# Graph network: three SAGE layers, then two relational layers with residual norms

A Trainium2 kernel in raw Bass, and a series of changes to it. Each change is traced through the code, then its result is given.

The edges are cut into chunks of 128, and DVE and PE first build a list of (chunk, node tile) steps in blocks of 512, kept in `src_steps`, `rel_steps`, `dst_steps` and `tile_words`. For each of five layers Pool gathers source rows into the eight-slot `ring`, PE multiplies each slot by a one-hot matrix, and DVE adds the result into one tile of `acc`. After a SAGE layer ACT scales the sums by the reciprocal of the degree, PE transposes and multiplies them, DVE adds the right-hand term, and SP stores the rows, those of the first two layers for the next gather; the third SAGE layer also adds the residual, normalises, and forms the relation products of the next table. Pool zeroes each tile of `acc` once ACT has taken it. Counting semaphores such as `summed`, `accumulated`, `cleared`, `tile_turned`, `tile_kept` and `rel_stored` carry all order between the engines, and PSUM slots and relation products are placed by bank.

## The inputs

The reference program's inputs, by name, type and shape:

~~~text
x: float32 [3125, 256]
src: int32 [50000]
dst: int32 [50000]
edge_type_8: int32 [50000]
L0_gnn_W1l: float32 [256, 256]
L0_gnn_b1l: float32 [256]
L0_gnn_W1r: float32 [256, 256]
L0_gnn_W2l: float32 [256, 256]
L0_gnn_b2l: float32 [256]
L0_gnn_W2r: float32 [256, 256]
L0_gnn_W3l: float32 [256, 256]
L0_gnn_b3l: float32 [256]
L0_gnn_W3r: float32 [256, 256]
L1_gnn_W0: float32 [8, 256, 256]
L1_gnn_b0: float32 [256]
L1_gnn_W1: float32 [8, 256, 256]
L1_gnn_b1: float32 [256]
~~~

## The kernel

This version passes the check below.

~~~python
from contextlib import ExitStack
import concourse.bass as bass
from concourse import mybir
P = 128
EPS = 1e-5
def build(nc, x, src, dst, edge_type, sage_w, sage_b, rel_w, rel_b, out, n_edges, n_rel):
    fp32, i32, u32 = mybir.dt.float32, mybir.dt.int32, mybir.dt.uint32
    bf16, u16 = mybir.dt.bfloat16, mybir.dt.uint16
    ALU, ACT, AX = mybir.AluOpType, mybir.ActivationFunctionType, mybir.AxisListType
    n_pad, D = x.shape
    TILES = n_pad // P
    CHUNKS = src.shape[0] // P
    DK = D // P
    CG = -(-CHUNKS // P)
    LAST = CHUNKS - (CG - 1) * P
    BLOCK = 512
    MAX_STEPS = CHUNKS * TILES
    MAX_BLOCKS = -(-MAX_STEPS // BLOCK)
    CAP = MAX_BLOCKS * BLOCK
    G = 8
    HALF = G // 2
    MAX_GROUPS = -(-MAX_STEPS // G)
    PACK, BITS = 4, 5
    assert TILES <= 1 << BITS and PACK * BITS <= 24
    U = 5
    assert TILES % U == 0
    ITER = TILES // U
    SAGE = len(sage_w)
    LAYERS = SAGE + len(rel_w)
    QR = 2
    QN = n_rel // QR
    RH = n_rel // 2
    DW = D + 1
    ctx = ExitStack()
    with ctx:
        def sb(name, shape, dt):
            return ctx.enter_context(nc.sbuf_tensor(name, shape, dt))
        def sem(name):
            return ctx.enter_context(nc.semaphore(name))
        h_dram = [nc.dram_tensor(f"h{n}_rows", (n_pad, D), fp32).ap() for n in range(SAGE - 1)]
        x1_dram = nc.dram_tensor("x1_rows", (n_pad, D), fp32).ap()
        rel_dram = [nc.dram_tensor(f"rel{n}_rows", (n_rel, n_pad, D), fp32).ap() for n in range(LAYERS - SAGE)]
        sources = [x, *h_dram] + [r.rearrange("r n d -> (r n) d") for r in rel_dram]
        acc = sb("acc", [P, TILES, DW], fp32)
        right = sb("right", [P, TILES, D], fp32)
        src_steps = sb("src_steps", [P, CAP], u16)
        rel_steps = sb("rel_steps", [P, CAP], u16)
        dst_steps = sb("dst_steps", [P, CAP], bf16)
        tile_words = sb("tile_words", [1, CAP // PACK], i32)
        ring = sb("ring", [P, G, DW], fp32)
        onehot = sb("onehot", [P, G, P], fp32)
        idx = sb("idx", [P, G], u32)
        w_sage = sb("w_sage", [P, SAGE, 2, DK, D], fp32)
        bias_sage = sb("bias_sage", [P, SAGE, D], fp32)
        bias_rel = sb("bias_rel", [P, LAYERS - SAGE, D], fp32)
        ident = sb("ident", [P, P], fp32)
        ones = sb("ones", [P, P], fp32)
        before = sb("before", [P, P], fp32)
        iota = sb("iota", [P, BLOCK], fp32)
        zeros = sb("zeros", [P, DW], fp32)
        rdeg = sb("rdeg", [P, TILES], fp32)
        counts = sb("counts", [1, 2], i32)
        small = sb("small", [P, 64], fp32)
        small_i = sb("small_i", [P, 2 * CG + 2], i32)
        stats = sb("stats", [P, U, 6], fp32)
        mv = sb("mv", [P, U, 2], fp32)
        rstd = sb("rstd", [P, U], fp32)
        late = sb("late", [P, (DK + 1) * n_rel * D], fp32)
        w_rel = late[:, 0:DK * n_rel * D].rearrange("p (k r d) -> p k r d", k=DK, r=n_rel)
        rel_out = late[:, DK * n_rel * D:(DK + 1) * n_rel * D].rearrange("p (h r d) -> p h r d", h=2, r=RH)
        rows = late[:, 0:4 * CG * P].rearrange("p (k g e) -> p k g e", k=4, g=CG)
        select = late[:, 4 * CG * P:8 * CG * P].rearrange("p (g s) -> p g s", g=CG)
        raw = late[:, 8 * CG * P:11 * CG * P].bitcast(i32).rearrange("p (k g e) -> p k g e", k=3, g=CG)
        assert BLOCK == CG * P and 11 * CG * P <= (DK + 1) * n_rel * D
        entry = sb("entry", [P, U, D], fp32)
        meanT = sb("meanT", [P, U, D], fp32)
        h_new = sb("h_new", [P, U, D], fp32)
        x_res = sb("x_res", [P, U, D], fp32)
        turned = sb("turned", [P, U, D], fp32)
        tile_row = onehot[:, 0:BLOCK // P, :].rearrange("p a b -> p (a b)")
        step_row = onehot[:, BLOCK // P:2 * BLOCK // P, :].rearrange("p a b -> p (a b)")
        ps = ctx.enter_context(nc.psum_tensor("ps", [P, 8, 512], fp32))
        ps_meanT = ps_y = ps_turned = ps_right = ps[:, 0:U, 0:D]
        rel_bank = [*range(U, 8), 0][:QN]
        ps_scan = ps[:, 5, 0:2 * CG]
        first_tile, tiles_of, start, end, base_less, totals = (
            small[:, n * CG:(n + 1) * CG] for n in range(6))
        total, block_base, least, most = small[:, 6 * CG:6 * CG + 1], small[:, 6 * CG + 1:6 * CG + 2], \
            small[:, 7 * CG:8 * CG], small[:, 8 * CG:9 * CG]
        in_use = small[:, 9 * CG:10 * CG]
        raw_cleared = sem("raw_cleared")
        edges_loaded = sem("edges_loaded")
        sage_w_loaded, bias_loaded = sem("sage_w_loaded"), sem("bias_loaded")
        rel_w_loaded = [sem(f"rel_w_loaded{n}") for n in range(LAYERS - SAGE)]
        dve_link = sem("dve_link")
        constants = sem("constants")
        dst_ready, dst_masked = sem("dst_ready"), sem("dst_masked")
        spans_ready, scanned = sem("spans_ready"), sem("scanned")
        counts_ready = sem("counts_ready")
        selected, listed = sem("selected"), sem("listed")
        block_link = sem("block_link")
        idx_ready = [sem(f"idx_ready{n}") for n in range(LAYERS)]
        landed = [[sem(f"landed{n}_{j}") for j in range(G)] for n in range(LAYERS)]
        onehot_ready = [sem(f"onehot_ready{n}") for n in range(LAYERS)]
        summed = [sem(f"summed{n}") for n in range(LAYERS)]
        accumulated = [sem(f"accumulated{n}") for n in range(LAYERS)]
        cleared = sem("cleared")
        deg_ready = sem("deg_ready")
        averaged, mean_turned, mean_kept = sem("averaged"), sem("mean_turned"), sem("mean_kept")
        y_ready, biased, h_ready = sem("y_ready"), sem("biased"), sem("h_ready")
        h_stored = [sem(f"h_stored_{u}") for u in range(U)]
        x_loaded = [sem(f"x_loaded_{u}") for u in range(U)]
        copied = sem("copied")
        tile_turned, tile_kept = sem("tile_turned"), sem("tile_kept")
        right_ready, right_kept = sem("right_ready"), sem("right_kept")
        rel_ready = sem("rel_ready")
        rel_biased = sem("rel_biased")
        rel_relu = sem("rel_relu")
        rel_stored = [sem(f"rel_stored_{h}") for h in range(2)]
        res_loaded = [sem(f"res_loaded_{u}") for u in range(U)]
        var_ready = [sem(f"var_ready{n}") for n in range(2)]
        std_ready = [sem(f"std_ready{n}") for n in range(2)]
        norm_link = [sem(f"norm_link{n}") for n in range(2)]
        normed = sem("normed")
        slots_freed, stats_taken = sem("slots_freed"), sem("stats_taken")
        res_added, last_added = sem("res_added"), sem("last_added")
        out_stored = [sem(f"out_stored{u}") for u in range(U)]
        block = ctx.enter_context(nc.Block())
        def node_rows(dram, t):
            return dram[bass.ds(t * P, P), :]
        def load_groups(eng):
            eng.wait_ge(counts_ready, 1)
            return eng.value_load(counts[0:1, 0:1], min_val=2, max_val=MAX_GROUPS)
        def load_blocks(eng):
            eng.wait_ge(counts_ready, 1)
            return eng.value_load(counts[0:1, 1:2], min_val=1, max_val=MAX_BLOCKS)
        def peeled(eng, n, body):
            body(0, True)
            with eng.Fori(1, n) as i:
                body(i, False)
        @block.sync
        def _(sp):
            sp.wait_ge(raw_cleared, 1)
            for k, e in enumerate((dst, src, edge_type)):
                full = (CG - 1) * P * P
                sp.dma_start(raw[:, k, 0:CG - 1, :],
                             e[0:full].rearrange("(g p e) -> p g e", g=CG - 1, p=P)).then_inc(edges_loaded, 16)
                sp.dma_start(raw[0:LAST, k, CG - 1, :],
                             e[full:full + LAST * P].rearrange("(p e) -> p e", p=LAST)).then_inc(edges_loaded, 16)
            for n, ws in enumerate(sage_w):
                for m, w in enumerate(ws):
                    sp.dma_start(w_sage[:, n, m, :, :],
                                 w.rearrange("(k p) o -> p k o", p=P)).then_inc(sage_w_loaded, 16)
            for n, b in enumerate(sage_b):
                sp.dma_start(bias_sage[:, n, :], b.partition_broadcast(P)).then_inc(bias_loaded, 16)
            for n, b in enumerate(rel_b):
                sp.dma_start(bias_rel[:, n, :], b.partition_broadcast(P)).then_inc(bias_loaded, 16)
            def load_rel_w(n):
                for k in range(DK):
                    sp.dma_start(w_rel[:, k, :, :],
                                 rel_w[n][:, k * P:(k + 1) * P, :].rearrange("r p o -> p r o")).then_inc(rel_w_loaded[n], 16)
            def load_x(i, first):
                for u in range(U):
                    if not first:
                        sp.wait_ge(tile_turned, (i - 1) * U + u + 1)
                    sp.dma_start(entry[:, u, :], node_rows(x, i * U + u)).then_inc(x_loaded[u], 16)
            peeled(sp, ITER, load_x)
            sp.wait_ge(counts_ready, 2)
            load_rel_w(0)
            def store_rels(n, i):
                for u in range(U):
                    t = i * U + u
                    for h in range(2):
                        sp.wait_ge(rel_relu, (n * TILES + t) * QN + (h + 1) * QN // 2)
                        sp.dma_start(rel_dram[n][RH * h:RH * (h + 1), bass.ds(t * P, P), :].rearrange("r p d -> p r d"),
                                     rel_out[:, h, :, :]).then_inc(rel_stored[h], 16)
            for n in range(SAGE):
                target = h_dram[n] if n < SAGE - 1 else x1_dram
                def store(i, first, n=n, target=target):
                    for u in range(U):
                        if n == SAGE - 1:
                            if not first:
                                sp.wait_ge(h_ready, n * TILES + (i - 1) * U + u + 1)
                            sp.dma_start(x_res[:, u, :], node_rows(x, i * U + u)).then_inc(res_loaded[u], 16)
                    for u in range(U):
                        sp.wait_ge(h_ready, n * TILES + i * U + u + 1)
                        sp.dma_start(node_rows(target, i * U + u), h_new[:, u, :]).then_inc(h_stored[u], 16)
                    if n == SAGE - 1:
                        store_rels(0, i)
                peeled(sp, ITER, store)
            for n in range(1, LAYERS - SAGE):
                sp.wait_ge(rel_ready, n * QN * TILES)
                load_rel_w(n)
                with sp.Fori(0, ITER) as i:
                    store_rels(n, i)
            for u in range(U):
                sp.wait_ge(h_stored[u], 16 * ITER * SAGE)
            def last(i, first):
                for u in range(U):
                    if not first:
                        sp.wait_ge(normed, (i - 1) * U + u + 1)
                    sp.dma_start(x_res[:, u, :], node_rows(x1_dram, i * U + u)).then_inc(res_loaded[u], 16)
                for u in range(U):
                    sp.wait_ge(normed, i * U + u + 1)
                    sp.dma_start(node_rows(out, i * U + u), h_new[:, u, :]).then_inc(out_stored[u], 16)
            peeled(sp, ITER, last)
            for u in range(U):
                sp.wait_ge(out_stored[u], 16 * ITER)
        @block.gpsimd
        def _(pool):
            pool.memset(raw[:, :, CG - 1, :], 0).then_inc(raw_cleared, 1)
            pool.iota(iota[:, :], pattern=[[1, BLOCK]], base=0, channel_multiplier=0,
                      allow_small_or_imprecise_dtypes=True).then_inc(constants, 1)
            pool.memset(ones[:, :], 1.0).then_inc(constants, 1)
            pool.memset(zeros[:, :], 0.0).then_inc(constants, 1)
            pool.memset(ring[:, :, D:DW], 1.0).then_inc(constants, 1)
            pool.memset(acc[:, :, :], 0.0).then_inc(cleared, 1)
            pool.wait_ge(constants, 3)
            pool.affine_select(out=ident[:, :], in_=zeros[:, 0:P], compare_op=ALU.not_equal, fill=1.0,
                               base=0, pattern=[[-1, P]], channel_multiplier=1).then_inc(constants, 1)
            pool.affine_select(out=before[:, :], in_=ones[:, :], compare_op=ALU.is_gt, fill=0.0,
                               base=0, pattern=[[1, P]], channel_multiplier=-1).then_inc(constants, 1)
            pool.affine_select(out=in_use, in_=ones[:, 0:CG], compare_op=ALU.is_ge, fill=0.0,
                               base=CHUNKS - 1, pattern=[[-P, CG]], channel_multiplier=-1).then_inc(constants, 1)
            pool.wait_ge(dst_ready, 1)
            pool.affine_select(out=rows[:, 0, :, :], in_=rows[:, 0, :, :], compare_op=ALU.is_ge,
                               fill=-float(1 << 14), base=n_edges - 1, pattern=[[-P * P, CG], [-1, P]],
                               channel_multiplier=-P).then_inc(dst_masked, 1)
            def clear_tiles(gate, base):
                with pool.Fori(0, TILES) as t:
                    pool.wait_ge(gate, base + t + 1)
                    pool.tensor_copy(acc[:, bass.ds(t, 1), :].rearrange("p a d -> p (a d)"),
                                     zeros[:, :]).then_inc(cleared, 1)
            def gathers(n):
                def group(g, first):
                    for j in range(G):
                        if j % HALF == 0:
                            pool.wait_ge(idx_ready[n], 2 * g + j // HALF + 1)
                        if not first:
                            pool.wait_ge(summed[n], (g - 1) * G + j + 1)
                            pool.sem_inc(slots_freed, 1)
                        pool.indirect_dma_start(
                            out=ring[:, j, 0:D], out_offset=None, in_=sources[n],
                            in_offset=bass.IndirectOffsetOnAxis(ap=idx[:, j:j + 1], axis=0),
                        ).then_inc(landed[n][j], 16)
                peeled(pool, groups, group)
            groups = load_groups(pool)
            for n in range(LAYERS):
                if 0 < n < SAGE:
                    for u in range(U):
                        pool.wait_ge(h_stored[u], 16 * ITER * n)
                elif n >= SAGE:
                    for h in range(2):
                        pool.wait_ge(rel_stored[h], 16 * TILES * (n + 1 - SAGE))
                gathers(n)
                if n < SAGE:
                    clear_tiles(averaged, n * TILES)
                elif n < LAYERS - 1:
                    clear_tiles(copied, 0)
        @block.scalar
        def _(act):
            def keep_turned(p, i, first):
                for u in range(U):
                    t = p * TILES + i * U + u
                    act.wait_ge(tile_turned, t + 1)
                    if p <= SAGE - 1:
                        if p > 0 or not first:
                            act.wait_ge(right_ready, t - U + 1)
                    elif p > SAGE or not first:
                        act.wait_ge(rel_ready, QN * (t - SAGE * TILES - U + 1))
                    act.activation(turned[:, u, :], ps_turned[:, u, :], ACT.Copy).then_inc(tile_kept, 1)
            def indices(n):
                steps = src_steps if n < SAGE else rel_steps
                def group(g, first):
                    for h in range(2):
                        if not first:
                            act.wait_ge(summed[n], (g - 1) * G + (h + 1) * HALF)
                        act.activation(idx[:, h * HALF:(h + 1) * HALF],
                                       steps[:, bass.ds(g * G + h * HALF, HALF)],
                                       ACT.Copy).then_inc(idx_ready[n], 1)
                peeled(act, groups, group)
            def sage_tail(n):
                act.wait_ge(accumulated[n], groups * G)
                if n == 0:
                    act.wait_ge(deg_ready, 1)
                def body(i, first):
                    for u in range(U):
                        t = i * U + u
                        if not first:
                            act.wait_ge(mean_turned, n * TILES + t - U + 1)
                        act.activation(entry[:, u, :], acc[:, bass.ds(t, 1), 0:D].rearrange("p a d -> p (a d)"),
                                       ACT.Copy, scale=rdeg[:, bass.ds(t, 1)]).then_inc(averaged, 1)
                    if n < SAGE - 1:
                        for u in range(U):
                            act.wait_ge(biased, n * TILES + i * U + u + 1)
                            act.activation(h_new[:, u, :], h_new[:, u, :], ACT.Relu).then_inc(h_ready, 1)
                    else:
                        act.wait_ge(var_ready[0], i + 1)
                        act.activation(rstd[:, :], rstd[:, :], ACT.Sqrt).then_inc(std_ready[0], 1)
                    keep_turned(n + 1, i, first)
                    if n == SAGE - 1:
                        rel_relus(0, i)
                peeled(act, ITER, body)
            def rel_relus(n, i):
                for u in range(U):
                    t = n * TILES + i * U + u
                    for q in range(QN):
                        act.wait_ge(rel_biased, t * QN + q + 1)
                        part = rel_out[:, q * QR // RH, q * QR % RH:q * QR % RH + QR, :]
                        act.activation(part, part, ACT.Relu).then_inc(rel_relu, 1)
            def second_table():
                act.wait_ge(accumulated[SAGE], groups * G)
                def body(i, first):
                    for u in range(U):
                        t = i * U + u
                        if not first:
                            act.wait_ge(tile_turned, (SAGE + 1) * TILES + t - U + 1)
                        act.activation(entry[:, u, :], acc[:, bass.ds(t, 1), 0:D].rearrange("p a d -> p (a d)"),
                                       ACT.Copy).then_inc(copied, 1)
                    keep_turned(SAGE + 1, i, first)
                    rel_relus(1, i)
                peeled(act, ITER, body)
            peeled(act, ITER, lambda i, first: keep_turned(0, i, first))
            groups = load_groups(act)
            act.wait_ge(counts_ready, 2)
            for n in range(LAYERS):
                indices(n)
                if n < SAGE:
                    sage_tail(n)
                elif n == SAGE:
                    second_table()
            with act.Fori(0, ITER) as i:
                act.wait_ge(var_ready[1], i + 1)
                act.activation(rstd[:, :], rstd[:, :], ACT.Sqrt).then_inc(std_ready[1], 1)
        @block.tensor
        def _(pe):
            def turn(slots, target, u):
                for d in range(DK):
                    last = pe.transpose(target[:, u, d * P:(d + 1) * P], slots[:, u, d * P:(d + 1) * P], ident[:, :])
                return last
            def multiply(target, slots, u, w):
                for d in range(DK):
                    last = pe.matmul(target, slots[:, u, d * P:(d + 1) * P], w[d], start=(d == 0), stop=(d == DK - 1))
                return last
            def rights(p, i):
                for u in range(U):
                    t = p * TILES + i * U + u
                    pe.wait_ge(tile_kept, t + 1)
                    multiply(ps_right[:, u, :], turned, u,
                             [w_sage[:, p, 1, d, :] for d in range(DK)]).then_inc(right_ready, 1)
            def rel_products(n, i, first):
                for u in range(U):
                    t = i * U + u
                    pe.wait_ge(tile_kept, (SAGE + n) * TILES + t + 1)
                    for q in range(QN):
                        if not first or u > 0:
                            pe.wait_ge(rel_biased, (n * TILES + t - 1) * QN + q + 1)
                        multiply(ps[:, rel_bank[q], :], turned, u,
                                 [w_rel[:, d, q * QR:(q + 1) * QR, :].rearrange("p r o -> p (r o)")
                                  for d in range(DK)]).then_inc(rel_ready, 1)
            def sums(n):
                def group(g, first):
                    pe.wait_ge(onehot_ready[n], g + 1)
                    for j in range(G):
                        if not first:
                            pe.wait_ge(accumulated[n], (g - 1) * G + j + 1)
                        pe.wait_ge(landed[n][j], 16 * (g + 1))
                        pe.matmul(ps[:, j, 0:DW], onehot[:, j, :], ring[:, j, :],
                                  start=True, stop=True).then_inc(summed[n], 1)
                peeled(pe, groups, group)
            def sage_tail(n):
                pe.wait_ge(accumulated[n], groups * G)
                def body(i, first):
                    for u in range(U):
                        t = i * U + u
                        pe.wait_ge(averaged, n * TILES + t + 1)
                        if not first:
                            if n < SAGE - 1:
                                pe.wait_ge(right_kept, (n + 1) * TILES + t - U + 1)
                            elif u in rel_bank:
                                pe.wait_ge(rel_biased, i * U * QN)
                        turn(entry, ps_meanT, u).then_inc(mean_turned, 1)
                    for u in range(U):
                        t = i * U + u
                        pe.wait_ge(mean_kept, n * TILES + t + 1)
                        multiply(ps_y[:, u, :], meanT, u,
                                 [w_sage[:, n, 0, d, :] for d in range(DK)]).then_inc(y_ready, 1)
                    for u in range(U):
                        t = i * U + u
                        pe.wait_ge(h_ready, n * TILES + t + 1)
                        turn(h_new, ps_turned, u).then_inc(tile_turned, 1)
                    if n < SAGE - 1:
                        rights(n + 1, i)
                    else:
                        rel_products(0, i, first)
                peeled(pe, ITER, body)
            def second_table():
                pe.wait_ge(accumulated[SAGE], groups * G)
                pe.wait_ge(rel_w_loaded[1], 16 * DK)
                def body(i, first):
                    for u in range(U):
                        t = i * U + u
                        pe.wait_ge(copied, t + 1)
                        if not first and u in rel_bank:
                            pe.wait_ge(rel_biased, (TILES + i * U) * QN)
                        turn(entry, ps_turned, u).then_inc(tile_turned, 1)
                    rel_products(1, i, first)
                peeled(pe, ITER, body)
            pe.wait_ge(constants, 7)
            pe.wait_ge(spans_ready, 1)
            pe.matmul(ps_scan[:, 0:CG], before[:, :], tiles_of, start=True, stop=True)
            pe.matmul(ps_scan[:, CG:2 * CG], ones[:, :], tiles_of, start=True, stop=True).then_inc(scanned, 1)
            blocks = load_blocks(pe)
            with pe.Fori(0, blocks) as b:
                pe.wait_ge(selected, b + 1)
                for k in range(4):
                    for g in range(CG):
                        last = pe.matmul(ps[:, k, :], rows[:, k, g, :], select[:, g, :],
                                         start=(g == 0), stop=(g == CG - 1))
                last.then_inc(listed, 1)
            pe.wait_ge(sage_w_loaded, 16 * 2 * SAGE)
            pe.wait_ge(counts_ready, 2)
            def x_pass(i, first):
                for u in range(U):
                    t = i * U + u
                    pe.wait_ge(x_loaded[u], 16 * (i + 1))
                    if not first:
                        pe.wait_ge(right_kept, t - U + 1)
                    turn(entry, ps_turned, u).then_inc(tile_turned, 1)
                rights(0, i)
            peeled(pe, ITER, x_pass)
            groups = load_groups(pe)
            for n in range(LAYERS):
                if n <= SAGE - 1:
                    pe.wait_ge(right_kept, (n + 1) * TILES)
                else:
                    pe.wait_ge(rel_biased, (n + 1 - SAGE) * QN * TILES)
                sums(n)
                if n == SAGE - 1:
                    pe.wait_ge(rel_w_loaded[0], 16 * DK)
                if n < SAGE:
                    sage_tail(n)
                elif n == SAGE:
                    second_table()
        @block.vector
        def _(dve):
            linked = [0]
            def link(ins):
                linked[0] += 1
                ins.then_inc(dve_link, 1)
                dve.wait_ge(dve_link, linked[0])
            dve.wait_ge(edges_loaded, 16 * 6)
            dve.tensor_copy(rows[:, 0, :, :], raw[:, 0, :, :]).then_inc(dst_ready, 1)
            dve.tensor_copy(rows[:, 1, :, :], raw[:, 1, :, :])
            link(dve.tensor_reduce(least, raw[:, 0, :, :], axis=AX.X, op=ALU.min))
            link(dve.tensor_reduce(most, raw[:, 0, :, :], axis=AX.X, op=ALU.max))
            link(dve.scalar_tensor_tensor(rows[:, 2, :, :], raw[:, 2, :, :], float(n_pad), rows[:, 1, :, :],
                                          op0=ALU.mult, op1=ALU.add))
            link(dve.tensor_copy(small_i[:, 0:2 * CG], small[:, 7 * CG:9 * CG]))
            link(dve.tensor_scalar(small_i[:, 0:2 * CG], small_i[:, 0:2 * CG], 7, None, op0=ALU.arith_shift_right))
            link(dve.tensor_copy(small[:, 7 * CG:9 * CG], small_i[:, 0:2 * CG]))
            link(dve.tensor_copy(first_tile, least))
            dve.wait_ge(constants, 7)
            link(dve.tensor_tensor(tiles_of, most, least, op=ALU.subtract))
            link(dve.tensor_scalar(tiles_of, tiles_of, 1.0, None, op0=ALU.add))
            link(dve.tensor_tensor(tiles_of, tiles_of, in_use, op=ALU.mult))
            dve.sem_inc(spans_ready, 1)
            dve.wait_ge(scanned, 1)
            link(dve.tensor_copy(totals, ps_scan[:, CG:2 * CG]))
            link(dve.tensor_copy(start, ps_scan[:, 0:CG]))
            for g in range(1, CG):
                for before_g in range(g):
                    link(dve.tensor_tensor(start[:, g:g + 1], start[:, g:g + 1], totals[:, before_g:before_g + 1],
                                           op=ALU.add))
            link(dve.tensor_tensor(end, start, tiles_of, op=ALU.add))
            link(dve.tensor_tensor(base_less, first_tile, start, op=ALU.subtract))
            link(dve.tensor_reduce(total, totals, axis=AX.X, op=ALU.add))
            for n, width in enumerate((G, BLOCK)):
                link(dve.tensor_scalar(small_i[:, 2 * CG + n:2 * CG + n + 1], total, float(width - 1), None, op0=ALU.add))
                link(dve.tensor_scalar(counts[0:1, n:n + 1], small_i[0:1, 2 * CG + n:2 * CG + n + 1],
                                       width.bit_length() - 1, None, op0=ALU.arith_shift_right))
            dve.sem_inc(counts_ready, 1)
            for g in range(CG):
                link(dve.tensor_scalar(rows[:, 3, g, :], ones[:, :], base_less[:, g:g + 1], None, op0=ALU.mult))
            link(dve.memset(block_base, 0.0))
            blocks = load_blocks(dve)
            dve.wait_ge(dst_masked, 1)
            LINKS = 2 * CG + 2 + 1 + (PACK - 1) + 3 + 3
            def list_block(b):
                at = [0]
                def chain(ins):
                    at[0] += 1
                    ins.then_inc(block_link, 1)
                    dve.wait_ge(block_link, b * LINKS + at[0])
                for g in range(CG):
                    chain(dve.tensor_scalar(tile_row, iota[:, :], start[:, g:g + 1], None, op0=ALU.is_ge))
                    chain(dve.scalar_tensor_tensor(select[:, g, :], iota[:, :], end[:, g:g + 1], tile_row,
                                                   op0=ALU.is_lt, op1=ALU.mult))
                dve.sem_inc(selected, 1)
                dve.wait_ge(listed, b + 1)
                chain(dve.scalar_tensor_tensor(tile_row, iota[:, :], block_base, ps[:, 3, :],
                                               op0=ALU.add, op1=ALU.add))
                chain(dve.tensor_scalar(tile_row, tile_row, float(TILES - 1), None, op0=ALU.min))
                chain(dve.scalar_tensor_tensor(dst_steps[:, bass.ds(b * BLOCK, BLOCK)], tile_row, -float(P),
                                               ps[:, 0, :], op0=ALU.mult, op1=ALU.add))
                quads = tile_row[0:1, :].rearrange("p (s k) -> p k s", k=PACK)
                words = step_row[0:1, 0:BLOCK // PACK]
                word = quads[:, PACK - 1, :]
                for k in reversed(range(PACK - 1)):
                    chain(dve.scalar_tensor_tensor(words, word, float(1 << BITS), quads[:, k, :],
                                                   op0=ALU.mult, op1=ALU.add))
                    word = words
                chain(dve.tensor_copy(tile_words[0:1, bass.ds(b * (BLOCK // PACK), BLOCK // PACK)], words))
                chain(dve.tensor_copy(src_steps[:, bass.ds(b * BLOCK, BLOCK)], ps[:, 1, :]))
                chain(dve.tensor_copy(rel_steps[:, bass.ds(b * BLOCK, BLOCK)], ps[:, 2, :]))
                chain(dve.tensor_scalar(start, start, -float(BLOCK), None, op0=ALU.add))
                chain(dve.tensor_scalar(end, end, -float(BLOCK), None, op0=ALU.add))
                chain(dve.tensor_scalar(block_base, block_base, float(BLOCK), None, op0=ALU.add))
                assert at[0] == LINKS
            with dve.Fori(0, blocks) as b:
                list_block(b)
            dve.sem_inc(counts_ready, 1)
            groups = load_groups(dve)
            def sums(n):
                def group(g, first):
                    if not first:
                        dve.wait_ge(summed[n], g * G)
                    dve.tensor_tensor(
                        onehot[:, :, :],
                        iota[:, 0:P].rearrange("p (a d) -> p a d", a=1).to_broadcast([P, G, P]),
                        dst_steps[:, bass.ds(g * G, G)].rearrange("p (g a) -> p g a", a=1).to_broadcast([P, G, P]),
                        op=ALU.is_equal).then_inc(onehot_ready[n], 1)
                    words = [dve.value_load(tile_words[0:1, bass.ds(g * (G // PACK) + w, 1)], min_val=0,
                                            max_val=(1 << BITS * PACK) - 1) for w in range(G // PACK)]
                    for j in range(G):
                        t = nc.s_assert_within((words[j // PACK] >> (BITS * (j % PACK))) & ((1 << BITS) - 1),
                                               0, TILES - 1,
                                               skip_runtime_bounds_check_because="the list holds numbers of tiles only")
                        dve.wait_ge(summed[n], g * G + j + 1)
                        if not (first and j == 0):
                            dve.wait_ge(accumulated[n], g * G + j)
                        tile = acc[:, bass.ds(t, 1), :].rearrange("p a d -> p (a d)")
                        dve.tensor_tensor(tile, tile, ps[:, j, 0:DW], op=ALU.add).then_inc(accumulated[n], 1)
                dve.wait_ge(cleared, n * TILES + 1)
                peeled(dve, groups, group)
                dve.wait_ge(accumulated[n], groups * G)
            NORM_LINKS = 2 * U + 2
            def norm(m, i, ready):
                at = [0]
                def chain(ins):
                    at[0] += 1
                    ins.then_inc(norm_link[m], 1)
                    dve.wait_ge(norm_link[m], i * NORM_LINKS + at[0])
                for u in range(U):
                    chain(dve.bn_stats(stats[:, u, :], h_new[:, u, :]))
                dve.sem_inc(stats_taken, 1)
                for u in range(U):
                    at[0] += 1
                    dve.bn_aggr(mv[:, u, :], stats[:, u, :]).then_inc(norm_link[m], 1)
                dve.wait_ge(norm_link[m], i * NORM_LINKS + at[0])
                dve.tensor_scalar(rstd[:, :], mv[:, :, 1], EPS, None, op0=ALU.add).then_inc(var_ready[m], 1)
                dve.wait_ge(std_ready[m], i + 1)
                chain(dve.reciprocal(rstd[:, :], rstd[:, :]))
                chain(dve.tensor_copy(mv[:, :, 1], rstd[:, :]))
                assert at[0] == NORM_LINKS
                for u in range(U):
                    dve.tensor_scalar(h_new[:, u, :], h_new[:, u, :], mv[:, u, 0:1], rstd[:, u:u + 1],
                                      op0=ALU.subtract, op1=ALU.mult).then_inc(ready, 1)
            def keep_rights(p, i):
                for u in range(U):
                    t = i * U + u
                    dve.wait_ge(right_ready, p * TILES + t + 1)
                    dve.tensor_tensor(right[:, bass.ds(t, 1), :].rearrange("p a d -> p (a d)"), ps_right[:, u, :],
                                      bias_sage[:, p, :], op=ALU.add).then_inc(right_kept, 1)
            def rel_biases(n, i, first):
                for u in range(U):
                    t = n * TILES + i * U + u
                    for q in range(QN):
                        dve.wait_ge(rel_ready, t * QN + q + 1)
                        if q % (QN // 2) == 0 and (n > 0 or not first or u > 0):
                            dve.wait_ge(rel_stored[2 * q // QN], 16 * t)
                        part = rel_out[:, q * QR // RH, q * QR % RH:q * QR % RH + QR, :]
                        dve.tensor_tensor(part, ps[:, rel_bank[q], :].rearrange("p (r d) -> p r d", r=QR),
                                          bias_rel[:, n:n + 1, :].to_broadcast([P, QR, D]),
                                          op=ALU.add).then_inc(rel_biased, 1)
            def sage_tail(n):
                def body(i, first):
                    for u in range(U):
                        t = n * TILES + i * U + u
                        dve.wait_ge(mean_turned, t + 1)
                        if not first:
                            dve.wait_ge(y_ready, t - U + 1)
                        dve.tensor_copy(meanT[:, u, :], ps_meanT[:, u, :]).then_inc(mean_kept, 1)
                    for u in range(U):
                        t = i * U + u
                        dve.wait_ge(y_ready, n * TILES + t + 1)
                        if n > 0 or not first:
                            dve.wait_ge(tile_turned, (n + 1) * TILES + t - U + 1)
                            dve.wait_ge(h_stored[u], 16 * (n * ITER + i))
                        dve.tensor_tensor(h_new[:, u, :], ps_y[:, u, :],
                                          right[:, bass.ds(t, 1), :].rearrange("p a d -> p (a d)"),
                                          op=ALU.add).then_inc(biased, 1)
                        if n == SAGE - 1:
                            dve.wait_ge(biased, n * TILES + t + 1)
                            dve.wait_ge(res_loaded[u], 16 * (i + 1))
                            dve.tensor_tensor(h_new[:, u, :], h_new[:, u, :], x_res[:, u, :],
                                              op=ALU.add).then_inc(res_added, 1)
                    if n < SAGE - 1:
                        keep_rights(n + 1, i)
                    else:
                        dve.wait_ge(res_added, (i + 1) * U)
                        norm(0, i, h_ready)
                        rel_biases(0, i, first)
                peeled(dve, ITER, body)
            dve.wait_ge(bias_loaded, 16 * LAYERS)
            with dve.Fori(0, ITER) as i:
                keep_rights(0, i)
            for n in range(LAYERS):
                sums(n)
                if n == 0:
                    link(dve.tensor_scalar(rdeg[:, :], acc[:, :, D], 1.0, None, op0=ALU.max))
                    link(dve.reciprocal(rdeg[:, :], rdeg[:, :]))
                    dve.sem_inc(deg_ready, 1)
                if n < SAGE:
                    sage_tail(n)
                elif n == SAGE:
                    peeled(dve, ITER, lambda i, first: rel_biases(1, i, first))
            def last(i, first):
                for u in range(U):
                    dve.wait_ge(res_loaded[u], 16 * (ITER + i + 1))
                    if not first:
                        dve.wait_ge(out_stored[u], 16 * i)
                    dve.tensor_tensor(h_new[:, u, :], x_res[:, u, :],
                                      acc[:, bass.ds(i * U + u, 1), 0:D].rearrange("p a d -> p (a d)"),
                                      op=ALU.add).then_inc(last_added, 1)
                dve.wait_ge(last_added, (i + 1) * U)
                norm(1, i, normed)
            for u in range(U):
                dve.wait_ge(h_stored[u], 16 * ITER * SAGE)
            peeled(dve, ITER, last)
def kernel(**inputs):
    import numpy as np
    import concourse.bacc as bacc
    from concourse.bass_utils import run_bass_kernel_spmd
    x = np.asarray(inputs["x"])
    n_nodes, d = x.shape
    n_edges = inputs["src"].shape[0]
    w_rel = [np.ascontiguousarray(inputs[f"L1_gnn_W{n}"]) for n in range(2)]
    n_rel = w_rel[0].shape[0]
    arrays = {
        "x": np.pad(x, ((0, -n_nodes % P), (0, 0))),
        **{k: np.pad(np.asarray(inputs[k]), (0, -n_edges % P), mode="edge") for k in ("src", "dst", "edge_type_8")},
        **{f"W{n}{s}": np.ascontiguousarray(np.asarray(inputs[f"L0_gnn_W{n}{s}"]).T) for n in (1, 2, 3) for s in "lr"},
        **{f"b{n}": np.asarray(inputs[f"L0_gnn_b{n}l"]) for n in (1, 2, 3)},
        **{f"Wrel{n}": w_rel[n] for n in range(2)},
        **{f"brel{n}": np.asarray(inputs[f"L1_gnn_b{n}"]) for n in range(2)},
    }
    nc = bacc.Bacc("TRN2", target_bir_lowering=False, num_devices=1)
    t = {k: nc.dram_tensor(f"in_{k}", a.shape, mybir.dt.from_np(a.dtype), kind="ExternalInput").ap()
         for k, a in arrays.items()}
    out = nc.dram_tensor("out", arrays["x"].shape, mybir.dt.float32, kind="ExternalOutput").ap()
    build(nc, t["x"], t["src"], t["dst"], t["edge_type_8"],
          [(t[f"W{n}l"], t[f"W{n}r"]) for n in (1, 2, 3)], [t[f"b{n}"] for n in (1, 2, 3)],
          [t["Wrel0"], t["Wrel1"]], [t["brel0"], t["brel1"]], out, n_edges, n_rel)
    r = run_bass_kernel_spmd(nc, [{f"in_{k}": a for k, a in arrays.items()}], core_ids=[0])
    return r.results[0]["out"][:n_nodes]
~~~

## The check

Each version is built for the chip and then run in the instruction-level simulator with its race detector on. The run must end, and the outputs must be finite and agree with the reference within bounds. A version can fail by a data race (a PSUM bank conflict among them), a semaphore race, a deadlock, NaN or inf, wrong values, a read of memory that it has not written, or a refusal by the build. The simulator fills memory that was never written with NaN and refuses most reads of bytes that still belong to an earlier tile.

## Change 1, to the kernel above

~~~diff
--- before.py
+++ after.py
@@ -388,6 +388,8 @@
                     for u in range(U):
                         t = i * U + u
                         pe.wait_ge(h_ready, n * TILES + t + 1)
+                        if not first:
+                            pe.wait_ge(tile_kept, (n + 1) * TILES + t - U + 1)
                         turn(h_new, ps_turned, u).then_inc(tile_turned, 1)
                     if n < SAGE - 1:
                         rights(n + 1, i)
@@ -401,8 +403,8 @@
                     for u in range(U):
                         t = i * U + u
                         pe.wait_ge(copied, t + 1)
-                        if not first and u in rel_bank:
-                            pe.wait_ge(rel_biased, (TILES + i * U) * QN)
+                        if not first:
+                            pe.wait_ge(tile_kept, (SAGE + 1) * TILES + t - U + 1)
                         turn(entry, ps_turned, u).then_inc(tile_turned, 1)
                     rel_products(1, i, first)
                 peeled(pe, ITER, body)
~~~

The change makes PE wait on `tile_kept` before reusing a `ps_turned` slot in `sage_tail` and `second_table`, where the `rel_biased` wait is dropped. Two things are to be checked: whether bank 0 in `second_table` is rewritten by `turn` only after `rel_biases` has read its last product there, and whether every new `tile_kept` threshold counts a copy that ACT can make by then.

`turn(entry, ps_turned, u)` writes bank `u`, and `rel_bank` is 5, 6, 7, 0, so with `u` 0 it rewrites the bank in which DVE reads product `q` 3. Ahead of it stands `pe.wait_ge(copied, t + 1)` with `t` = 5i. ACT raises `copied` to 5i + 1 in trip i, behind `rel_relus(1, i)` of trip i - 1. The last wait there is for `rel_biased` at (TILES + 5i) * 4, the count that the dropped line asked for. ScalarE's queue is strict FIFO, as the Trainium skill's PSUM page states, so that copy carries the order and bank 0 has been read.

The copy for pass p, trip i, slot u brings `tile_kept` to p * TILES + 5i + u + 1. The new thresholds name pass `n + 1` or `SAGE + 1` and trip i - 1. In that trip PE already waited for the same counts, in `rights` or `rel_products`, before it went on. Each count has therefore been reached by then, so every threshold is met when PE arrives.

Verdict: it passes the check.

Result: the version passed the check.

## Change 2, to the kernel above

~~~diff
--- before.py
+++ after.py
@@ -97,7 +97,7 @@
         dst_ready, dst_masked = sem("dst_ready"), sem("dst_masked")
         spans_ready, scanned = sem("spans_ready"), sem("scanned")
         counts_ready = sem("counts_ready")
-        selected, listed = sem("selected"), sem("listed")
+        selected, listed, list_taken = sem("selected"), sem("listed"), sem("list_taken")
         block_link = sem("block_link")
         idx_ready = [sem(f"idx_ready{n}") for n in range(LAYERS)]
         landed = [[sem(f"landed{n}_{j}") for j in range(G)] for n in range(LAYERS)]
@@ -167,13 +167,6 @@
             peeled(sp, ITER, load_x)
             sp.wait_ge(counts_ready, 2)
             load_rel_w(0)
-            def store_rels(n, i):
-                for u in range(U):
-                    t = i * U + u
-                    for h in range(2):
-                        sp.wait_ge(rel_relu, (n * TILES + t) * QN + (h + 1) * QN // 2)
-                        sp.dma_start(rel_dram[n][RH * h:RH * (h + 1), bass.ds(t * P, P), :].rearrange("r p d -> p r d"),
-                                     rel_out[:, h, :, :]).then_inc(rel_stored[h], 16)
             for n in range(SAGE):
                 target = h_dram[n] if n < SAGE - 1 else x1_dram
                 def store(i, first, n=n, target=target):
@@ -185,14 +178,18 @@
                     for u in range(U):
                         sp.wait_ge(h_ready, n * TILES + i * U + u + 1)
                         sp.dma_start(node_rows(target, i * U + u), h_new[:, u, :]).then_inc(h_stored[u], 16)
-                    if n == SAGE - 1:
-                        store_rels(0, i)
                 peeled(sp, ITER, store)
-            for n in range(1, LAYERS - SAGE):
-                sp.wait_ge(rel_ready, n * QN * TILES)
-                load_rel_w(n)
-                with sp.Fori(0, ITER) as i:
-                    store_rels(n, i)
+            for n in range(LAYERS - SAGE):
+                def store_rel(t, first, n=n):
+                    for h in range(2):
+                        sp.wait_ge(rel_relu, n * QN * TILES + QN * t + (h + 1) * QN // 2)
+                        sp.dma_start(rel_dram[n][RH * h:RH * (h + 1), bass.ds(t * P, P), :].rearrange("r p d -> p r d"),
+                                     rel_out[:, h, :, :]).then_inc(rel_stored[h], 16)
+                if n > 0:
+                    sp.wait_ge(rel_ready, n * QN * TILES)
+                    load_rel_w(n)
+                with sp.Fori(0, TILES) as t:
+                    store_rel(t, False)
             for u in range(U):
                 sp.wait_ge(h_stored[u], 16 * ITER * SAGE)
             def last(i, first):
@@ -214,7 +211,7 @@
             pool.memset(ones[:, :], 1.0).then_inc(constants, 1)
             pool.memset(zeros[:, :], 0.0).then_inc(constants, 1)
             pool.memset(ring[:, :, D:DW], 1.0).then_inc(constants, 1)
-            pool.memset(acc[:, :, :], 0.0).then_inc(cleared, 1)
+            pool.memset(acc[:, :, :], 0.0).then_inc(cleared, TILES)
             pool.wait_ge(constants, 3)
             pool.affine_select(out=ident[:, :], in_=zeros[:, 0:P], compare_op=ALU.not_equal, fill=1.0,
                                base=0, pattern=[[-1, P]], channel_multiplier=1).then_inc(constants, 1)
@@ -413,6 +410,7 @@
             blocks = load_blocks(pe)
             with pe.Fori(0, blocks) as b:
                 pe.wait_ge(selected, b + 1)
+                pe.wait_ge(list_taken, b)
                 for k in range(4):
                     for g in range(CG):
                         last = pe.matmul(ps[:, k, :], rows[:, k, g, :], select[:, g, :],
@@ -492,6 +490,7 @@
                     at[0] += 1
                     ins.then_inc(block_link, 1)
                     dve.wait_ge(block_link, b * LINKS + at[0])
+                dve.wait_ge(listed, b)
                 for g in range(CG):
                     chain(dve.tensor_scalar(tile_row, iota[:, :], start[:, g:g + 1], None, op0=ALU.is_ge))
                     chain(dve.scalar_tensor_tensor(select[:, g, :], iota[:, :], end[:, g:g + 1], tile_row,
@@ -517,6 +516,7 @@
                 chain(dve.tensor_scalar(end, end, -float(BLOCK), None, op0=ALU.add))
                 chain(dve.tensor_scalar(block_base, block_base, float(BLOCK), None, op0=ALU.add))
                 assert at[0] == LINKS
+                dve.sem_inc(list_taken, 1)
             with dve.Fori(0, blocks) as b:
                 list_block(b)
             dve.sem_inc(counts_ready, 1)
@@ -541,7 +541,7 @@
                             dve.wait_ge(accumulated[n], g * G + j)
                         tile = acc[:, bass.ds(t, 1), :].rearrange("p a d -> p (a d)")
                         dve.tensor_tensor(tile, tile, ps[:, j, 0:DW], op=ALU.add).then_inc(accumulated[n], 1)
-                dve.wait_ge(cleared, n * TILES + 1)
+                dve.wait_ge(cleared, (n + 1) * TILES)
                 peeled(dve, groups, group)
                 dve.wait_ge(accumulated[n], groups * G)
             NORM_LINKS = 2 * U + 2
~~~

The change moves the relation stores into a loop of their own after the SAGE stores, adds `list_taken` and `listed` waits, and recounts `cleared`. Two things are to be checked: whether every `rel_stored` value that `rel_biases` awaits can arrive while SP is still in the last `store` loop, and whether `cleared` reaches `(n + 1) * TILES` before each layer's `sums`.

In trip 0 of `sage_tail(2)` DVE's `norm(0, i, h_ready)` brings `h_ready` to 2 * TILES + 5, and `rel_biases(0, i, first)` follows. For `u` 0 no store is awaited, and `rel_biased` reaches 4. For `u` 1, `q` 0 the line `dve.wait_ge(rel_stored[2 * q // QN], 16 * t)` asks `rel_stored[0]` for 16. `store_rel` raises it, and SP gets there only after the whole of `peeled(sp, ITER, store)` for `n` 2. In trip 1 of that loop SP waits for `h_ready` at 2 * TILES + 6, which trip 1 of DVE's tail raises. DVE waits for SP, and SP waits for DVE. PE, at `u` 2, and ACT, at `u` 1, both ask `rel_biased` for 5 and stop behind them.

The memset raises `cleared` by TILES. `clear_tiles` adds TILES in each of layers 0 to 2 and, gated by `copied`, in layer 3. Before layer n the total is (n + 1) * TILES, exactly what `sums` awaits. The recount holds, but the circle stops the kernel in the third layer's tail.

Verdict: it deadlocks.

Result: the version deadlocked.

~~~text
DeadlockException: Deadlock detected!
simulate(): machine quiescent with 51 timeline(s) still parked — deadlock:
  core 0 I-1711: parked on SemWait { wait: SyncWait { sync_type: semaphore, id: 201, ant_name: Some("rel_biased"), wait_mode: sem_ge_imm, wait_value: Some(5), wait_reg: None }, receive_overhead_ns: 8 }
  core 0 I-1713: parked on DeviceAcquire { device: Engine { engine: Activation, component: WAIT_STAGE }, role: OTHER, parts: DeviceParts { mask: 65535, mode: 0 } }
  core 0 I-1715: parked on DeviceAcquire { device: Engine { engine: Activation, component: WAIT_STAGE }, role: OTHER, parts: DeviceParts { mask: 65535, mode: 0 } }
  core 0 I-1717: parked on DeviceAcquire { device: Engine { engine: Activation, component: WAIT_STAGE }, role: OTHER, parts: DeviceParts { mask: 65535, mode: 0 } }
[cut]
~~~

## Change 3, to the kernel above

~~~diff
--- before.py
+++ after.py
@@ -97,7 +97,7 @@
         dst_ready, dst_masked = sem("dst_ready"), sem("dst_masked")
         spans_ready, scanned = sem("spans_ready"), sem("scanned")
         counts_ready = sem("counts_ready")
-        selected, listed = sem("selected"), sem("listed")
+        selected, listed, list_taken = sem("selected"), sem("listed"), sem("list_taken")
         block_link = sem("block_link")
         idx_ready = [sem(f"idx_ready{n}") for n in range(LAYERS)]
         landed = [[sem(f"landed{n}_{j}") for j in range(G)] for n in range(LAYERS)]
@@ -214,7 +214,7 @@
             pool.memset(ones[:, :], 1.0).then_inc(constants, 1)
             pool.memset(zeros[:, :], 0.0).then_inc(constants, 1)
             pool.memset(ring[:, :, D:DW], 1.0).then_inc(constants, 1)
-            pool.memset(acc[:, :, :], 0.0).then_inc(cleared, 1)
+            pool.memset(acc[:, :, :], 0.0).then_inc(cleared, TILES)
             pool.wait_ge(constants, 3)
             pool.affine_select(out=ident[:, :], in_=zeros[:, 0:P], compare_op=ALU.not_equal, fill=1.0,
                                base=0, pattern=[[-1, P]], channel_multiplier=1).then_inc(constants, 1)
@@ -238,7 +238,6 @@
                             pool.wait_ge(idx_ready[n], 2 * g + j // HALF + 1)
                         if not first:
                             pool.wait_ge(summed[n], (g - 1) * G + j + 1)
-                            pool.sem_inc(slots_freed, 1)
                         pool.indirect_dma_start(
                             out=ring[:, j, 0:D], out_offset=None, in_=sources[n],
                             in_offset=bass.IndirectOffsetOnAxis(ap=idx[:, j:j + 1], axis=0),
@@ -355,7 +354,7 @@
                     for q in range(QN):
                         if not first or u > 0:
                             pe.wait_ge(rel_biased, (n * TILES + t - 1) * QN + q + 1)
-                        multiply(ps[:, rel_bank[q], :], turned, u,
+                        multiply(ps[:, q, :], turned, u,
                                  [w_rel[:, d, q * QR:(q + 1) * QR, :].rearrange("p r o -> p (r o)")
                                   for d in range(DK)]).then_inc(rel_ready, 1)
             def sums(n):
@@ -413,6 +412,7 @@
             blocks = load_blocks(pe)
             with pe.Fori(0, blocks) as b:
                 pe.wait_ge(selected, b + 1)
+                pe.wait_ge(list_taken, b)
                 for k in range(4):
                     for g in range(CG):
                         last = pe.matmul(ps[:, k, :], rows[:, k, g, :], select[:, g, :],
@@ -492,6 +492,7 @@
                     at[0] += 1
                     ins.then_inc(block_link, 1)
                     dve.wait_ge(block_link, b * LINKS + at[0])
+                dve.wait_ge(listed, b)
                 for g in range(CG):
                     chain(dve.tensor_scalar(tile_row, iota[:, :], start[:, g:g + 1], None, op0=ALU.is_ge))
                     chain(dve.scalar_tensor_tensor(select[:, g, :], iota[:, :], end[:, g:g + 1], tile_row,
@@ -517,6 +518,7 @@
                 chain(dve.tensor_scalar(end, end, -float(BLOCK), None, op0=ALU.add))
                 chain(dve.tensor_scalar(block_base, block_base, float(BLOCK), None, op0=ALU.add))
                 assert at[0] == LINKS
+                dve.sem_inc(list_taken, 1)
             with dve.Fori(0, blocks) as b:
                 list_block(b)
             dve.sem_inc(counts_ready, 1)
@@ -541,7 +543,7 @@
                             dve.wait_ge(accumulated[n], g * G + j)
                         tile = acc[:, bass.ds(t, 1), :].rearrange("p a d -> p (a d)")
                         dve.tensor_tensor(tile, tile, ps[:, j, 0:DW], op=ALU.add).then_inc(accumulated[n], 1)
-                dve.wait_ge(cleared, n * TILES + 1)
+                dve.wait_ge(cleared, (n + 1) * TILES)
                 peeled(dve, groups, group)
                 dve.wait_ge(accumulated[n], groups * G)
             NORM_LINKS = 2 * U + 2
~~~

The change writes relation products to banks `ps[:, q, :]`, adds `list_taken` and `listed` waits, recounts `cleared`, and drops the `slots_freed` increment. Two things are to be checked: whether a `ring` slot is refilled in `gathers` only after `summed` shows it consumed, and whether `rel_biases` reads the same banks that `rel_products` writes.

A gather into `ring[:, j, 0:D]` for group g stands behind `pool.wait_ge(summed[n], (g - 1) * G + j + 1)`. PE raises `summed[n]` once per matmul on `ring[:, j, :]`, and matmuls complete in program order, so this count is slot `j` of group g - 1. `slots_freed` occurs only in its declaration and in the removed increment. The slot is refilled after use.

`rel_products` now writes `ps[:, q, :]`, banks 0 to 3, while `rel_biases` still reads `ps[:, rel_bank[q], :]`, banks 5, 6, 7, 0. Product 0 raises `rel_ready`, and DVE then reads all 512 columns of bank 5. That bank has two writers: `ps_scan`, 8 columns, and the matmul into `ps[:, j, 0:DW]` with `j` 5, which covers 257 columns, since two rows of D = 256 fill a bank. Columns 257 to 511 have never been written.

Products 1 to 3 also overwrite `ps_turned` slots 1 to 3 when PE has waited only for ACT's copy of slot 0. That is a second fault; the read of bank 5 hangs on product 0 alone and meets the unwritten columns whatever the timing.

Verdict: it reads memory that it has not written, or goes out of bounds.

Result: the version read memory that it had not written, or went out of bounds.

~~~text
RuntimeError: Attempt to read data for psum tensor ps (id: 1) accessed memory that's partially uninitialized
~~~

## Change 4, to the kernel above

~~~diff
--- before.py
+++ after.py
@@ -97,7 +97,7 @@
         dst_ready, dst_masked = sem("dst_ready"), sem("dst_masked")
         spans_ready, scanned = sem("spans_ready"), sem("scanned")
         counts_ready = sem("counts_ready")
-        selected, listed = sem("selected"), sem("listed")
+        selected, listed, list_taken = sem("selected"), sem("listed"), sem("list_taken")
         block_link = sem("block_link")
         idx_ready = [sem(f"idx_ready{n}") for n in range(LAYERS)]
         landed = [[sem(f"landed{n}_{j}") for j in range(G)] for n in range(LAYERS)]
@@ -214,7 +214,7 @@
             pool.memset(ones[:, :], 1.0).then_inc(constants, 1)
             pool.memset(zeros[:, :], 0.0).then_inc(constants, 1)
             pool.memset(ring[:, :, D:DW], 1.0).then_inc(constants, 1)
-            pool.memset(acc[:, :, :], 0.0).then_inc(cleared, 1)
+            pool.memset(acc[:, :, :], 0.0).then_inc(cleared, TILES)
             pool.wait_ge(constants, 3)
             pool.affine_select(out=ident[:, :], in_=zeros[:, 0:P], compare_op=ALU.not_equal, fill=1.0,
                                base=0, pattern=[[-1, P]], channel_multiplier=1).then_inc(constants, 1)
@@ -517,6 +517,7 @@
                 chain(dve.tensor_scalar(end, end, -float(BLOCK), None, op0=ALU.add))
                 chain(dve.tensor_scalar(block_base, block_base, float(BLOCK), None, op0=ALU.add))
                 assert at[0] == LINKS
+                dve.sem_inc(list_taken, 1)
             with dve.Fori(0, blocks) as b:
                 list_block(b)
             dve.sem_inc(counts_ready, 1)
~~~

The change lets the initial memset of `acc` raise `cleared` by `TILES` and adds a `list_taken` increment at the end of each `list_block`. Two things are to be checked: whether the `cleared` wait in `sums` holds every layer back until all tiles of `acc` are zeroed, and whether `selected` and `listed` order PE and DVE in the block loop without a wait on `list_taken`.

The memset brings `cleared` to TILES, and each copy in `clear_tiles` adds 1. The wait in `sums` is still `dve.wait_ge(cleared, n * TILES + 1)`. Layer 0 asks for 1, and the memset covers all of `acc`. Layer 1 asks for TILES + 1, which the first copy of `clear_tiles(averaged, n * TILES)` already gives, so TILES - 1 copies go unawaited. The gathers that lead to `summed[1]` stand behind these copies on Pool, but only in issue order: the Trainium skill's GPSIMD page says a Q7 core starts the next instruction while other cores may still be writing. The add `dve.tensor_tensor(tile, tile, ps[:, j, 0:DW], op=ALU.add)` thus reads a tile of `acc` with no order against Pool's zeroing of it.

In block b PE writes banks 0 to 3 behind `selected` at b + 1. DVE raises that after every link of block b - 1 has been awaited, its bank reads included, and rewrites `select` only after `listed` reached b. This loop is ordered without `list_taken`; the race on `acc` in layer 1 remains.

Verdict: it fails with a data race.

Result: the version failed with a data race.

~~~text
RaceCondition: Single-core race (core 0)
READ(acc) without proper synchronization with prior op WRITE(acc) which is Pool instruction #433, but this READ is only synchronized with Pool instructions through #432.
Prior Instruction I-866 :  PL TensorCopy out=[dt.float32@acc_set:R[Pool_tmp_871][[6425, 128], [1, 257]]] in=[dt.float32@zeros_set:[[257, 128], [1, 257]]]  update:S[cleared]++1
Current Instruction I-4751 : DVE TensorTensor out=[dt.float32@acc_set:R[DVE_tmp_4760][[6425, 128], [1, 257]]] in=[dt.float32@acc_set:R[DVE_tmp_4760][[6425, 128], [1, 257]], dt.float32@ps_set+512:[[4096, 128], [1, 257]]] op=AluOpType.add  update:S[accumulated1]++1
~~~

## Change 5, to the kernel above

~~~diff
--- before.py
+++ after.py
@@ -185,14 +185,18 @@
                     for u in range(U):
                         sp.wait_ge(h_ready, n * TILES + i * U + u + 1)
                         sp.dma_start(node_rows(target, i * U + u), h_new[:, u, :]).then_inc(h_stored[u], 16)
-                    if n == SAGE - 1:
-                        store_rels(0, i)
                 peeled(sp, ITER, store)
-            for n in range(1, LAYERS - SAGE):
-                sp.wait_ge(rel_ready, n * QN * TILES)
-                load_rel_w(n)
-                with sp.Fori(0, ITER) as i:
-                    store_rels(n, i)
+            for n in range(LAYERS - SAGE):
+                def store_rel(t, first, n=n):
+                    for h in range(2):
+                        sp.wait_ge(rel_relu, n * QN * TILES + QN * t + (h + 1) * QN // 2)
+                        sp.dma_start(rel_dram[n][RH * h:RH * (h + 1), bass.ds(t * P, P), :].rearrange("r p d -> p r d"),
+                                     rel_out[:, h, :, :]).then_inc(rel_stored[h], 16)
+                if n > 0:
+                    sp.wait_ge(rel_ready, n * QN * TILES)
+                    load_rel_w(n)
+                with sp.Fori(0, TILES) as t:
+                    store_rel(t, False)
             for u in range(U):
                 sp.wait_ge(h_stored[u], 16 * ITER * SAGE)
             def last(i, first):
@@ -214,7 +218,7 @@
             pool.memset(ones[:, :], 1.0).then_inc(constants, 1)
             pool.memset(zeros[:, :], 0.0).then_inc(constants, 1)
             pool.memset(ring[:, :, D:DW], 1.0).then_inc(constants, 1)
-            pool.memset(acc[:, :, :], 0.0).then_inc(cleared, 1)
+            pool.memset(acc[:, :, :], 0.0).then_inc(cleared, TILES)
             pool.wait_ge(constants, 3)
             pool.affine_select(out=ident[:, :], in_=zeros[:, 0:P], compare_op=ALU.not_equal, fill=1.0,
                                base=0, pattern=[[-1, P]], channel_multiplier=1).then_inc(constants, 1)
~~~

The change stores relation rows in a per-tile loop after all SAGE stores and lets the initial memset of `acc` raise `cleared` by `TILES`. Two things are to be checked: whether the `cleared` wait in `sums` covers every tile that `clear_tiles` zeroes for that layer, and whether SP can finish the last `store` loop without DVE needing a `rel_stored` increment issued after it.

`cleared` now stands at TILES after the memset, and `clear_tiles` adds one per tile behind each layer but the last. `sums` still opens with `dve.wait_ge(cleared, n * TILES + 1)`. Before layer 1 all tiles are zeroed at 2 * TILES, but the wait asks for TILES + 1, the count after one copy. DVE's adds of layer 1 then read and write tiles of `acc` chosen by `tile_words`, while the other TILES - 1 copies by Pool are unawaited. The gathers that feed `summed[1]` come later on Pool's queue, which orders their issue and not the completion of the copies. The read of `acc` races with the zeroing.

SP now reaches `store_rel` after the last trip of `store` for `n` 2. In trip 0 of `sage_tail(2)`, `rel_biases` with `u` 1 asks `rel_stored[0]` for 16, while SP in trip 1 waits for `h_ready` at 2 * TILES + 6, raised by DVE's trip 1. That is a circle and a second fault. It lies in the third layer's tail, and the race on `acc` occurs in the sums of the second layer, so the race is met first.

Verdict: it fails with a data race.

Result: the version failed with a data race.

~~~text
RaceCondition: Single-core race (core 0)
READ(acc) without proper synchronization with prior op WRITE(acc) which is Pool instruction #433, but this READ is only synchronized with Pool instructions through #432.
Prior Instruction I-703 :  PL TensorCopy out=[dt.float32@acc_set:R[Pool_tmp_708][[6425, 128], [1, 257]]] in=[dt.float32@zeros_set:[[257, 128], [1, 257]]]  update:S[cleared]++1
Current Instruction I-4587 : DVE TensorTensor out=[dt.float32@acc_set:R[DVE_tmp_4596][[6425, 128], [1, 257]]] in=[dt.float32@acc_set:R[DVE_tmp_4596][[6425, 128], [1, 257]], dt.float32@ps_set+512:[[4096, 128], [1, 257]]] op=AluOpType.add  update:S[accumulated1]++1
~~~

## Change 6, on top of change 1

~~~diff
--- before.py
+++ after.py
@@ -97,7 +97,7 @@
         dst_ready, dst_masked = sem("dst_ready"), sem("dst_masked")
         spans_ready, scanned = sem("spans_ready"), sem("scanned")
         counts_ready = sem("counts_ready")
-        selected, listed = sem("selected"), sem("listed")
+        selected, listed, list_taken = sem("selected"), sem("listed"), sem("list_taken")
         block_link = sem("block_link")
         idx_ready = [sem(f"idx_ready{n}") for n in range(LAYERS)]
         landed = [[sem(f"landed{n}_{j}") for j in range(G)] for n in range(LAYERS)]
@@ -214,7 +214,7 @@
             pool.memset(ones[:, :], 1.0).then_inc(constants, 1)
             pool.memset(zeros[:, :], 0.0).then_inc(constants, 1)
             pool.memset(ring[:, :, D:DW], 1.0).then_inc(constants, 1)
-            pool.memset(acc[:, :, :], 0.0).then_inc(cleared, 1)
+            pool.memset(acc[:, :, :], 0.0).then_inc(cleared, TILES)
             pool.wait_ge(constants, 3)
             pool.affine_select(out=ident[:, :], in_=zeros[:, 0:P], compare_op=ALU.not_equal, fill=1.0,
                                base=0, pattern=[[-1, P]], channel_multiplier=1).then_inc(constants, 1)
@@ -415,6 +415,7 @@
             blocks = load_blocks(pe)
             with pe.Fori(0, blocks) as b:
                 pe.wait_ge(selected, b + 1)
+                pe.wait_ge(list_taken, b)
                 for k in range(4):
                     for g in range(CG):
                         last = pe.matmul(ps[:, k, :], rows[:, k, g, :], select[:, g, :],
@@ -494,6 +495,7 @@
                     at[0] += 1
                     ins.then_inc(block_link, 1)
                     dve.wait_ge(block_link, b * LINKS + at[0])
+                dve.wait_ge(listed, b)
                 for g in range(CG):
                     chain(dve.tensor_scalar(tile_row, iota[:, :], start[:, g:g + 1], None, op0=ALU.is_ge))
                     chain(dve.scalar_tensor_tensor(select[:, g, :], iota[:, :], end[:, g:g + 1], tile_row,
@@ -519,6 +521,7 @@
                 chain(dve.tensor_scalar(end, end, -float(BLOCK), None, op0=ALU.add))
                 chain(dve.tensor_scalar(block_base, block_base, float(BLOCK), None, op0=ALU.add))
                 assert at[0] == LINKS
+                dve.sem_inc(list_taken, 1)
             with dve.Fori(0, blocks) as b:
                 list_block(b)
             dve.sem_inc(counts_ready, 1)
@@ -543,7 +546,7 @@
                             dve.wait_ge(accumulated[n], g * G + j)
                         tile = acc[:, bass.ds(t, 1), :].rearrange("p a d -> p (a d)")
                         dve.tensor_tensor(tile, tile, ps[:, j, 0:DW], op=ALU.add).then_inc(accumulated[n], 1)
-                dve.wait_ge(cleared, n * TILES + 1)
+                dve.wait_ge(cleared, (n + 1) * TILES)
                 peeled(dve, groups, group)
                 dve.wait_ge(accumulated[n], groups * G)
             NORM_LINKS = 2 * U + 2
~~~

The change adds `list_taken` and `listed` waits to the block loops, raises `cleared` by `TILES` at the initial memset, and makes `sums` wait for `(n + 1) * TILES`. Two things are to be checked: whether the `selected`, `listed` and `list_taken` waits form no cycle between PE and DVE, and whether `cleared` reaches its threshold in every layer, the last included.

In block b DVE builds `select`, raises `selected` to b + 1, waits for `listed` at b + 1, and raises `list_taken` to b + 1 at the end. PE waits for `selected` at b + 1 and then for `list_taken` at b. DVE's program raises `list_taken` to b in block b - 1, ahead of the increment of `selected` for block b, so the second wait asks for a value already given. DVE's new `dve.wait_ge(listed, b)` repeats the wait of block b - 1, and in block 0 it asks for 0. Neither wait adds an edge that points backwards, so no cycle forms.

The memset counts TILES. Pool's `clear_tiles` adds TILES in layers 0, 1 and 2 behind `averaged`, and TILES in layer 3 behind `copied`, since 3 < `LAYERS - 1`. Before layer n the total is TILES + n * TILES, equal to `(n + 1) * TILES`; for layer 4 both are 5 * TILES. The gates are raised by ACT in the tail of the layer before, ahead of the `sums` that waits, so every threshold is reached and stands for a fully zeroed `acc`.

Verdict: it passes the check.

Result: the version passed the check.

## Change 7, on top of change 6

~~~diff
--- before.py
+++ after.py
@@ -80,9 +80,12 @@
         tile_row = onehot[:, 0:BLOCK // P, :].rearrange("p a b -> p (a b)")
         step_row = onehot[:, BLOCK // P:2 * BLOCK // P, :].rearrange("p a b -> p (a b)")
         ps = ctx.enter_context(nc.psum_tensor("ps", [P, 8, 512], fp32))
-        ps_meanT = ps_y = ps_turned = ps_right = ps[:, 0:U, 0:D]
-        rel_bank = [*range(U, 8), 0][:QN]
-        ps_scan = ps[:, 5, 0:2 * CG]
+        flat = ps[:, :, :].rearrange("p b c -> p (b c)")
+        ps_meanT, ps_y, ps_turned = (
+            flat[:, n * U * D:(n + 1) * U * D].rearrange("p (u d) -> p u d", u=U) for n in range(3))
+        ps_scan = ps[:, 4, 0:2 * CG]
+        ps_right = ps_meanT
+        assert 2 * U * D >= QN * 512
         first_tile, tiles_of, start, end, base_less, totals = (
             small[:, n * CG:(n + 1) * CG] for n in range(6))
         total, block_base, least, most = small[:, 6 * CG:6 * CG + 1], small[:, 6 * CG + 1:6 * CG + 2], \
@@ -167,13 +170,6 @@
             peeled(sp, ITER, load_x)
             sp.wait_ge(counts_ready, 2)
             load_rel_w(0)
-            def store_rels(n, i):
-                for u in range(U):
-                    t = i * U + u
-                    for h in range(2):
-                        sp.wait_ge(rel_relu, (n * TILES + t) * QN + (h + 1) * QN // 2)
-                        sp.dma_start(rel_dram[n][RH * h:RH * (h + 1), bass.ds(t * P, P), :].rearrange("r p d -> p r d"),
-                                     rel_out[:, h, :, :]).then_inc(rel_stored[h], 16)
             for n in range(SAGE):
                 target = h_dram[n] if n < SAGE - 1 else x1_dram
                 def store(i, first, n=n, target=target):
@@ -185,14 +181,18 @@
                     for u in range(U):
                         sp.wait_ge(h_ready, n * TILES + i * U + u + 1)
                         sp.dma_start(node_rows(target, i * U + u), h_new[:, u, :]).then_inc(h_stored[u], 16)
-                    if n == SAGE - 1:
-                        store_rels(0, i)
                 peeled(sp, ITER, store)
-            for n in range(1, LAYERS - SAGE):
-                sp.wait_ge(rel_ready, n * QN * TILES)
-                load_rel_w(n)
-                with sp.Fori(0, ITER) as i:
-                    store_rels(n, i)
+            for n in range(LAYERS - SAGE):
+                def store_rel(t, first, n=n):
+                    for h in range(2):
+                        sp.wait_ge(rel_relu, n * QN * TILES + QN * t + (h + 1) * QN // 2)
+                        sp.dma_start(rel_dram[n][RH * h:RH * (h + 1), bass.ds(t * P, P), :].rearrange("r p d -> p r d"),
+                                     rel_out[:, h, :, :]).then_inc(rel_stored[h], 16)
+                if n > 0:
+                    sp.wait_ge(rel_ready, n * QN * TILES)
+                    load_rel_w(n)
+                with sp.Fori(0, TILES) as t:
+                    store_rel(t, False)
             for u in range(U):
                 sp.wait_ge(h_stored[u], 16 * ITER * SAGE)
             def last(i, first):
@@ -355,7 +355,7 @@
                     for q in range(QN):
                         if not first or u > 0:
                             pe.wait_ge(rel_biased, (n * TILES + t - 1) * QN + q + 1)
-                        multiply(ps[:, rel_bank[q], :], turned, u,
+                        multiply(ps[:, q, :], turned, u,
                                  [w_rel[:, d, q * QR:(q + 1) * QR, :].rearrange("p r o -> p (r o)")
                                   for d in range(DK)]).then_inc(rel_ready, 1)
             def sums(n):
@@ -377,12 +377,14 @@
                         if not first:
                             if n < SAGE - 1:
                                 pe.wait_ge(right_kept, (n + 1) * TILES + t - U + 1)
-                            elif u in rel_bank:
+                            elif u == 0:
                                 pe.wait_ge(rel_biased, i * U * QN)
                         turn(entry, ps_meanT, u).then_inc(mean_turned, 1)
                     for u in range(U):
                         t = i * U + u
                         pe.wait_ge(mean_kept, n * TILES + t + 1)
+                        if not first:
+                            pe.wait_ge(biased, n * TILES + t - U + 1)
                         multiply(ps_y[:, u, :], meanT, u,
                                  [w_sage[:, n, 0, d, :] for d in range(DK)]).then_inc(y_ready, 1)
                     for u in range(U):
@@ -428,8 +430,10 @@
                     t = i * U + u
                     pe.wait_ge(x_loaded[u], 16 * (i + 1))
                     if not first:
-                        pe.wait_ge(right_kept, t - U + 1)
+                        pe.wait_ge(tile_kept, t - U + 1)
                     turn(entry, ps_turned, u).then_inc(tile_turned, 1)
+                if not first:
+                    pe.wait_ge(right_kept, i * U)
                 rights(0, i)
             peeled(pe, ITER, x_pass)
             groups = load_groups(pe)
@@ -585,7 +589,7 @@
                         if q % (QN // 2) == 0 and (n > 0 or not first or u > 0):
                             dve.wait_ge(rel_stored[2 * q // QN], 16 * t)
                         part = rel_out[:, q * QR // RH, q * QR % RH:q * QR % RH + QR, :]
-                        dve.tensor_tensor(part, ps[:, rel_bank[q], :].rearrange("p (r d) -> p r d", r=QR),
+                        dve.tensor_tensor(part, ps[:, q, :].rearrange("p (r d) -> p r d", r=QR),
                                           bias_rel[:, n:n + 1, :].to_broadcast([P, QR, D]),
                                           op=ALU.add).then_inc(rel_biased, 1)
             def sage_tail(n):
~~~

The change packs `ps_meanT`, `ps_y` and `ps_turned` into separate PSUM ranges, puts relation products in banks `q`, and moves relation stores after the SAGE stores. Two things are to be checked: whether each packed range is read before PE or `rel_products` writes over it, and whether SP reaches `store_rel` in time for the `rel_stored` waits in `rel_biases`.

Two rows of D fill a 512-column bank, so D is 256 and a slot is half a bank. With U = 5 each packed range has 1280 columns, and `ps_turned` starts at column 2560: slots 0 and 1 share bank 5. In trip 0 of `x_pass`, the transposes of slot 0 raise `tile_turned` to 1, which releases `act.wait_ge(tile_turned, t + 1)`, and ACT reads slot 0. PE goes on to slot 1 behind `pe.wait_ge(x_loaded[u], 16 * (i + 1))` alone. From trip 1 on `tile_kept` guards a slot's own bytes, but here PE's write and ACT's read of bank 5 are unordered. The Trainium skill's PSUM page says two engines on one bank and quadrant collide even on disjoint columns, and the hardware does not arbitrate.

SP reaches `store_rel` only after `store` for `n` 2, whose trip 1 needs `h_ready` from DVE's trip 1. DVE stops in trip 0, `u` 1, asking `rel_stored[0]` for 16. This circle is a second fault, but it lies in the third layer; the collision in `x_pass` precedes every layer.

Verdict: it fails with a data race.

Result: the version failed with a data race.

~~~text
PsumBankConflict: PSUM bank conflict (core 0): Activation READ(ps) and the earlier PE WRITE(ps) both use PSUM bank 5, partitions 0-31, and nothing orders them: the earlier instruction is PE instruction #22 and engine Activation is only synchronized with PE instructions through #20. Two engines may not access one 2048-byte PSUM bank within the same 32-partition quadrant at the same time, reads included and whether or not their bytes overlap (here partitions 0-127 on PE and 0-127 on Activation): the bank is one single-ported RAM per partition and the hardware does not arbitrate. On trn2 the NEFF runs to completion and NRT reports TRAINIUM_NC_ERROR_TYPE_PSUM_COLLISION (NRT_EXEC_COMPLETED_WITH_ERR, code 1004), a colliding read can return corrupted data and a colliding Activation or DVE write is mostly dropped; measured for every pairing of a PE write, an Activation read or write and a DVE read or write in one block, clean across quadrants and across banks. Order the two with a semaphore wait, or put them on different banks. (neuron-cc's scheduler fences such pairs, in a pass concourse does not run; Tile serializes the accesses to each PSUM bank.)
[cut]
~~~
